# Five Toeplitz slots loaded in halves, with one slot over retired phase-1 buffers, five convolution banks, and the first y copy moved to the Vector engine

A Trainium2 kernel in raw Bass, reviewed for correctness before it was run.

## The reference

~~~python
import numpy as np
import jax
import jax.numpy as jnp
def _softmax(x, axis=-1):
    return jax.nn.softmax(x, axis=axis)
def _gelu(x):
    return jax.nn.gelu(x, approximate=True)
def _silu(x):
    return jax.nn.silu(x)
def _sigmoid(x):
    return jax.nn.sigmoid(x)
def _layernorm(x, axis=-1, eps=1e-05):
    m = jnp.mean(x, axis=axis, keepdims=True)
    v = jnp.var(x, axis=axis, keepdims=True)
    return (x - m) / jnp.sqrt(v + eps)
def _scatter_add(tgt, idx, src, axis=0):
    return tgt.at[idx].add(src)
def _segment_sum(src, seg, n):
    return jax.ops.segment_sum(src, seg, n)
kernel_name = 'mk_adaln_d1_jaxref_r8_5b7c06'
def setup_inputs(seed: int=0):
    np.random.seed(seed)
    _w = jnp.asarray
    def _L0_attn_setup():
        import jax, jax.numpy as jnp
        import numpy as np
        B, L, D, S, K, FF = (2, 512, 128, 16, 3, 336)
        EPS = 1e-06
        def rmsnorm(x, w):
            var = jnp.mean(x * x, axis=-1, keepdims=True)
            return x * jax.lax.rsqrt(var + EPS) * w
        key = jax.random.key(seed)
        ks = jax.random.split(key, 12)
        return {'u': jax.random.normal(ks[0], (B, L, D), jnp.float32), 'pre_norm_w': jnp.ones((D,), jnp.float32), 'in_proj_w': jax.random.normal(ks[1], (3 * D, D), jnp.float32) * D ** (-0.5), 'short_w': jax.random.normal(ks[2], (3 * D, 1, K), jnp.float32) * 0.3, 'short_b': jax.random.normal(ks[3], (3 * D,), jnp.float32) * 0.02, 'log_poles': -(jax.random.uniform(ks[4], (D, S, 1), jnp.float32) * 0.3 + 0.001), 'residues': jax.random.normal(ks[5], (D, S), jnp.float32) * S ** (-0.5), 'D_skip': jax.random.normal(ks[6], (D,), jnp.float32) * 0.02, 'out_proj_w': jax.random.normal(ks[7], (D, D), jnp.float32) * D ** (-0.5), 'post_norm_w': jnp.ones((D,), jnp.float32), 'l1_w': jax.random.normal(ks[8], (FF, D), jnp.float32) * D ** (-0.5), 'l2_w': jax.random.normal(ks[9], (FF, D), jnp.float32) * D ** (-0.5), 'l3_w': jax.random.normal(ks[10], (D, FF), jnp.float32) * FF ** (-0.5)}
    _L0_attn_in = _L0_attn_setup()
    def _L0_ffn_setup():
        import jax, jax.numpy as jnp
        import numpy as np
        D_MODEL = 128
        HIDDEN = 512
        N_ROUTING = 2
        key = jax.random.key(seed)
        ks = jax.random.split(key, 10)
        s = 0.02
        x = jax.random.normal(ks[0], (4, 512, D_MODEL), dtype=jnp.float32)
        gate_w = jax.random.normal(ks[1], (N_ROUTING, D_MODEL), dtype=jnp.float32) * s
        w1 = jax.random.normal(ks[2], (N_ROUTING, D_MODEL, HIDDEN), dtype=jnp.float32) * s
        b1 = jax.random.normal(ks[3], (N_ROUTING, HIDDEN), dtype=jnp.float32) * s
        w2 = jax.random.normal(ks[4], (N_ROUTING, HIDDEN, D_MODEL), dtype=jnp.float32) * s
        b2 = jax.random.normal(ks[5], (N_ROUTING, D_MODEL), dtype=jnp.float32) * s
        sw1 = jax.random.normal(ks[6], (D_MODEL, HIDDEN), dtype=jnp.float32) * s
        sb1 = jax.random.normal(ks[7], (HIDDEN,), dtype=jnp.float32) * s
        sw2 = jax.random.normal(ks[8], (HIDDEN, D_MODEL), dtype=jnp.float32) * s
        sb2 = jax.random.normal(ks[9], (D_MODEL,), dtype=jnp.float32) * s
        return {'x': x, 'gate_w': gate_w, 'w1': w1, 'b1': b1, 'w2': w2, 'b2': b2, 'sw1': sw1, 'sb1': sb1, 'sw2': sw2, 'sb2': sb2}
    _L0_ffn_in = _L0_ffn_setup()
    _L0_c = _w((lambda *s: np.random.randn(*s).astype(np.float32) * 0.05)(32, 128))
    _L0_wmod = _w((lambda *s: np.random.randn(*s).astype(np.float32) * 0.05)(128, 6 * 128) * 128 ** (-0.5))
    _d = {'L0_attn_u': _L0_attn_in['u'], 'L0_attn_pre_norm_w': _L0_attn_in['pre_norm_w'], 'L0_attn_in_proj_w': _L0_attn_in['in_proj_w'], 'L0_attn_short_w': _L0_attn_in['short_w'], 'L0_attn_short_b': _L0_attn_in['short_b'], 'L0_attn_log_poles': _L0_attn_in['log_poles'], 'L0_attn_residues': _L0_attn_in['residues'], 'L0_attn_D_skip': _L0_attn_in['D_skip'], 'L0_attn_out_proj_w': _L0_attn_in['out_proj_w'], 'L0_attn_post_norm_w': _L0_attn_in['post_norm_w'], 'L0_attn_l1_w': _L0_attn_in['l1_w'], 'L0_attn_l2_w': _L0_attn_in['l2_w'], 'L0_attn_l3_w': _L0_attn_in['l3_w'], 'L0_ffn_gate_w': _L0_ffn_in['gate_w'], 'L0_ffn_w1': _L0_ffn_in['w1'], 'L0_ffn_b1': _L0_ffn_in['b1'], 'L0_ffn_w2': _L0_ffn_in['w2'], 'L0_ffn_b2': _L0_ffn_in['b2'], 'L0_ffn_sw1': _L0_ffn_in['sw1'], 'L0_ffn_sb1': _L0_ffn_in['sb1'], 'L0_ffn_sw2': _L0_ffn_in['sw2'], 'L0_ffn_sb2': _L0_ffn_in['sb2'], 'L0_c': _L0_c, 'L0_wmod': _L0_wmod}
    _x0 = _d['L0_attn_u']
    _d['L0_attn_u'] = jax.random.normal(jax.random.fold_in(jax.random.key(seed), 1), (32, 256, 128), dtype=_x0.dtype)
    del _x0
    return _d
def reference(L0_attn_u, L0_attn_pre_norm_w, L0_attn_in_proj_w, L0_attn_short_w, L0_attn_short_b, L0_attn_log_poles, L0_attn_residues, L0_attn_D_skip, L0_attn_out_proj_w, L0_attn_post_norm_w, L0_attn_l1_w, L0_attn_l2_w, L0_attn_l3_w, L0_ffn_gate_w, L0_ffn_w1, L0_ffn_b1, L0_ffn_w2, L0_ffn_b2, L0_ffn_sw1, L0_ffn_sb1, L0_ffn_sw2, L0_ffn_sb2, L0_c, L0_wmod):
    def _L0_attn_ref(u, pre_norm_w, in_proj_w, short_w, short_b, log_poles, residues, D_skip, out_proj_w, post_norm_w, l1_w, l2_w, l3_w):
        import jax, jax.numpy as jnp
        import numpy as np
        B, L, D, S, K, FF = (2, 512, 128, 16, 3, 336)
        EPS = 1e-06
        def rmsnorm(x, w):
            var = jnp.mean(x * x, axis=-1, keepdims=True)
            return x * jax.lax.rsqrt(var + EPS) * w
        Lc = u.shape[1]
        z = rmsnorm(u, pre_norm_w) @ in_proj_w.T
        zc = z.transpose(0, 2, 1)
        z_pre = jax.lax.conv_general_dilated(zc, short_w, window_strides=(1,), padding=[(K - 1, 0)], dimension_numbers=('NCH', 'OIH', 'NCH'), feature_group_count=3 * D)
        z_pre = z_pre + short_b[None, :, None]
        x2, x1, v = jnp.split(z_pre, 3, axis=1)
        t = jnp.arange(Lc, dtype=jnp.float32)
        h = jnp.sum(residues[:, :, None] * jnp.exp(log_poles * t[None, None, :]), axis=1)
        xv = x1 * v
        n = 2 * Lc
        Xf = jnp.fft.rfft(xv, n=n)
        Hf = jnp.fft.rfft(h, n=n)
        yconv = jnp.fft.irfft(Xf * Hf[None], n=n)[..., :Lc]
        y = (yconv + xv * D_skip[None, :, None]) * x2
        y = y.transpose(0, 2, 1)
        y = y @ out_proj_w.T + u
        zm = rmsnorm(y, post_norm_w)
        mlp = jax.nn.gelu(zm @ l1_w.T) * (zm @ l2_w.T) @ l3_w.T
        return y + mlp
    def _L0_ffn_ref(x, gate_w, w1, b1, w2, b2, sw1, sb1, sw2, sb2):
        import jax, jax.numpy as jnp
        import numpy as np
        D_MODEL = 128
        HIDDEN = 512
        N_ROUTING = 2
        B, S, D = x.shape
        xf = x.reshape(-1, D)
        gate_scores = xf @ gate_w.T
        gate_probs = jax.nn.softmax(gate_scores, axis=-1)
        top1 = jnp.argmax(gate_probs, axis=-1)
        one_hot = jax.nn.one_hot(top1, N_ROUTING, dtype=xf.dtype)
        masked = xf[None, :, :] * one_hot.T[:, :, None]
        h = jax.nn.relu(jnp.einsum('end,edh->enh', masked, w1) + b1[:, None, :])
        expert_out = jnp.einsum('enh,ehd->end', h, w2) + b2[:, None, :]
        routing_output = expert_out.sum(axis=0)
        shared = jax.nn.relu(xf @ sw1 + sb1) @ sw2 + sb2
        return (routing_output + shared).reshape(B, S, D)
    x = L0_attn_u
    mod = (_silu(L0_c) @ L0_wmod).reshape(L0_c.shape[0], 6, 1, -1)
    sa, ca, ga, sb, cb, gb = (mod[:, 0], mod[:, 1], mod[:, 2], mod[:, 3], mod[:, 4], mod[:, 5])
    ga = (2 * (ga >= 0) - 1) * jnp.maximum(jnp.abs(ga), 0.25)
    gb = (2 * (gb >= 0) - 1) * jnp.maximum(jnp.abs(gb), 0.25)
    h = _layernorm(x, axis=-1) * (1 + ca) + sa
    x = x + ga * _L0_attn_ref(h, L0_attn_pre_norm_w, L0_attn_in_proj_w, L0_attn_short_w, L0_attn_short_b, L0_attn_log_poles, L0_attn_residues, L0_attn_D_skip, L0_attn_out_proj_w, L0_attn_post_norm_w, L0_attn_l1_w, L0_attn_l2_w, L0_attn_l3_w)
    h = _layernorm(x, axis=-1) * (1 + cb) + sb
    x = x + gb * _L0_ffn_ref(h, L0_ffn_gate_w, L0_ffn_w1, L0_ffn_b1, L0_ffn_w2, L0_ffn_b2, L0_ffn_sw1, L0_ffn_sb1, L0_ffn_sw2, L0_ffn_sb2)
    return x
_drawn_inputs = setup_inputs
def setup_inputs(seed=0):
    import zlib
    import numpy as np
    out = dict(_drawn_inputs(seed))
    spreads = {'L0_attn_pre_norm_w': (1.0, 0.2), 'L0_attn_post_norm_w': (1.0, 0.2)}
    factors = {'L0_attn_short_b': 6.381,
     'L0_attn_D_skip': 30.778,
     'L0_ffn_gate_w': 4.705,
     'L0_ffn_w1': 4.013,
     'L0_ffn_b1': 8.0,
     'L0_ffn_w2': 3.286,
     'L0_ffn_b2': 7.859,
     'L0_ffn_sw1': 4.058,
     'L0_ffn_sb1': 8.0,
     'L0_ffn_sw2': 3.283,
     'L0_ffn_sb2': 8.0}
    for name, (base, spread) in spreads.items():
        noise = np.random.default_rng([zlib.crc32(name.encode()), seed]).standard_normal(out[name].shape)
        drawn = base * np.exp(spread * noise) if base else spread * noise
        out[name] = jnp.asarray(drawn.astype(out[name].dtype))
    for name, factor in factors.items():
        out[name] = (out[name] * factor).astype(out[name].dtype)
    return out
~~~

## The kernel before

This version passed the check below.

Parts that the change does not touch are left out, as marked.

~~~python
from contextlib import ExitStack
import concourse.bass as bass
from concourse import mybir
F32 = mybir.dt.float32
F32R = mybir.dt.float32r
BF16 = mybir.dt.bfloat16
ALU = mybir.AluOpType
ACT = mybir.ActivationFunctionType
ds = bass.ds
P = 128
LN_EPS = 1e-5
RMS_EPS = 1e-6
TILES = 4
GT = TILES * P
def pack_columns(widths):
    at, out = 0, {}
    for name, w in widths:
        out[name] = (at, at + w)
        at += w
    return out, at
def setup_columns(batch, poles, length):
    return pack_columns([("cT", batch), ("residues", poles), ("log_poles", poles), ("d_skip", 1),
                         ("short_w", 9), ("short_b", 3), ("pre_w", 1), ("post_w", 1), ("gate", 2),
                         ("ident", P), ("time", length)])
def weight_columns(hidden):
    return pack_columns([("out", P), ("down", 3 * hidden), ("up_b", 3 * hidden // P)])
def split_columns(ff, hidden):
    return pack_columns([("l1", ff), ("l2", ff), ("up", 3 * hidden), ("gate", P)])
def adaln_block(nc, x, setup, wmod, win, weights, raw, l3w, rows, out, batch, length, poles, ff, hidden):
    TOK = batch * length
    NG = TOK // GT
    NT = TOK // P
    SEQ = GT // length
    FFC = 3
    FW = ff // FFC
    UP = 3 * hidden // P
    CG = 8
    NCG = P // CG
    PARTS = 3
    REG = PARTS * CG * NT
    HW = 3 * P
    SLOTS = 4
    assert length == 2 * P and ff % FFC == 0 and FW <= P and NCG % SLOTS == 0
    sc, setup_w = setup_columns(batch, poles, length)
    wc, weights_w = weight_columns(hidden)
    fc, split_w = split_columns(ff, hidden)
    raw_w = split_w - P
    MOD = 7
    with ExitStack() as ctx:
        def sb(name, shape, dt=F32):
            return ctx.enter_context(nc.sbuf_tensor(name, shape, dt))
        def sem(name):
            return ctx.enter_context(nc.semaphore(name))
        bank = [ctx.enter_context(nc.psum_tensor(f"bank{i}", [P, 512], F32)) for i in range(8)]
        filt_dram = nc.dram_tensor("filter_parts", [P, PARTS * HW], BF16)
        mod_dram = nc.dram_tensor("modulation", [batch, MOD * P], F32)
        cst = sb("cst", [P, setup_w - length])
        w_sb = sb("w_sb", [P, weights_w])
        l3_sb = sb("l3_sb", [FW, FFC * P])
        w_hi = sb("w_hi", [P, split_w], F32R)
        w_lo = sb("w_lo", [P, split_w], F32R)
        res = sb("res", [P, TOK])
        x2T = sb("x2T", [P, TOK])
        xv = sb("xv", [P, NCG * REG], BF16)
        y_all = xv[:, :].bitcast(F32)
        toep_w = CG * PARTS * 2 * P
        stats = sb("stats", [P, TILES * 6])
        mv = sb("mv", [P, TILES * 2])
        rstd = sb("rstd", [P, TILES])
        sumsq = sb("sumsq", [P, TILES])
        rms = sb("rms", [P, TILES])
        half = sb("half", [P, TILES])
        gate_diff = sb("gate_diff", [P, 1])
        with ExitStack() as early:
            def sb1(name, width, dt=F32):
                return early.enter_context(nc.sbuf_tensor(name, [P, width], dt))
            toep = sb1("toep", SLOTS * toep_w, BF16)
            win_x1 = sb1("win_x1", P)
            win_taps = sb1("win_taps", 6 * P)
            silu_c = sb1("silu_c", batch)
            mod1 = sb1("mod1", SEQ * 2 * P)
            hT = [sb1(f"hT{i}", GT) for i in range(2)]
            hnorm, acc1, accv, xvT, rest = (sb1(n, GT) for n in ("hnorm", "acc1", "accv", "xvT", "rest"))
        hid = sb("hid", [P, UP * GT])
        mlp = sb("mlp", [FW, FFC * GT])
        yx, y2, yc, xin, ffo, cent2 = (sb(n, [P, GT]) for n in ("yx", "y2", "yc", "xin", "ffo", "cent2"))
        znorm = hn2 = yx
        zT, h2T, h2T1, h2T0 = ([sb(f"{n}_{h}", [P, GT], F32R) for h in ("hi", "lo")] for n in ("zT", "h2T", "h2T1", "h2T0"))
        mod3 = sb("mod3", [P, SEQ * 4 * P])
        modg = sb("modg", [P, SEQ * P])
        junk2 = sb("junk2", [P, GT], BF16)
        def C(name):
            return cst[:, sc[name][0]:sc[name][1]]
        def W(name):
            return w_sb[:, wc[name][0]:wc[name][1]]
        ident = C("ident")
        P1_LAG = 4
        wmod_at = TOK - raw_w - 6 * P
        filt_at = wmod_at - 3 * length - PARTS * HW // 2
        filt, filt_r, time = (x2T[:, filt_at + i * length:filt_at + (i + 1) * length] for i in range(3))
        filt_p = x2T[:, wmod_at - PARTS * HW // 2:wmod_at].bitcast(BF16)
        assert filt_at >= GT
        decay = [y_all[:, i * length:(i + 1) * length] for i in range(poles)]
        mod_at = poles * length
        mod_sb = y_all[0:batch, mod_at:mod_at + MOD * P]
        bias2 = y_all[0:batch, mod_at + MOD * P:mod_at + (MOD + 3) * P]
        sign = y_all[0:batch, mod_at + (MOD + 3) * P:mod_at + (MOD + 5) * P]
        taps_row = y_all[:, mod_at + (MOD + 5) * P:mod_at + (MOD + 11) * P]
        win_sb = y_all[:, mod_at + (MOD + 11) * P:mod_at + (MOD + 14) * P]
        raw_sb = x2T[:, TOK - raw_w:TOK]
        wmod_sb = x2T[:, TOK - raw_w - 6 * P:TOK - raw_w]
        names = """setup_in time_in wmod_in win_in raw_in w_in x_in0 x_in1 x_in2 rows_in mod_out filt_out silu mod_mm mod_a mod_b mod_c mod_ready
        half_set decay_done filt_acc filt_zero filt_sum filt_d filt_1 filt_2 filt_3 filt_ready win_scaled w_hi_s w_lo_s gate_set
        mod1_in bn1 mvar1 veps1 rstd1_s cent_s h_s sumsq1_s meps1 rms1_s hnorm_s trh hT_s z_s zx2_s acc_s x2_s tap1 conv_s
        xvT_s trx xv1_s rest_s xv2_s rest_free
        conv_mm y_act y_dve
        yc_s trY yx_s up_mm up_act up_dve outp y2_s sumsq2 meps2 rms2 znorm_s trZ zT_hi zT_lo l3_mm xu_g xu_s ag_s xn_s
        bn2 mvar2 veps2 rstd2_s cent2_s h2_s trH h2T_hi h2T_lo router x1_s x0_s down_mm down_free addb fin
        xin_in mod3_in modg_in stored""".split()
        S = {n: sem(n) for n in names}
        toep_in = [sem(f"toep_in{i}") for i in range(SLOTS)]
        passed = {str(e.engine): sem(f"passed{i}") for i, e in enumerate((nc.scalar, nc.vector, nc.gpsimd))}
        block = ctx.enter_context(nc.Block())
        x_tok = x.rearrange("(t p) c -> p t c", p=P)
        xin3 = xin[:, :].rearrange("p (t c) -> p t c", c=P)
        out_tok = out.rearrange("(t p) c -> p t c", p=P)
        res3 = res[:, :].rearrange("p (t c) -> p t c", c=P)
        def hold(engine, name, value):
            engine.wait_ge(S[name], value)
            engine.sem_inc(passed[str(engine.engine)], 1)
        def tok(s, j):
            return res[:, ds(s * GT + j * P, P)]
        def group(s):
            return res[:, ds(s * GT, GT)]
        def by_channel(ap):
            return ap.rearrange("p (j g c) -> p g c j", j=TILES, c=CG)
        def packed(ap):
            return ap.rearrange("p (g c j) -> p g c j", j=TILES, c=CG)
        def xv_part(n, s):
            v = xv[:, :].rearrange("p (g q) -> p g q", q=REG)[:, :, n * CG * NT:(n + 1) * CG * NT]
            return v.rearrange("p g (c t) -> p g c t", t=NT)[:, :, :, ds(s * TILES, TILES)]
        def y_group(s):
            v = y_all.rearrange("p (g q) -> p g q", q=REG // 2)[:, :, 0:CG * NT]
            return v.rearrange("p g (c t) -> p g c t", t=NT)[:, :, :, ds(s * TILES, TILES)]
        def mod_rows(first, count, s):
            v = mod_dram.ap()[ds(s * SEQ, SEQ), first * P:(first + count) * P]
            return bass.AP(tensor=v.tensor, offset=v.offset, ap=[[0, P]] + [list(d) for d in v.ap])
        def mod_tile(t, row, rows, b):
            at = (b * rows + row) * P
            return t[:, at:at + P]
        def per_sequence(t, row, rows):
            v = t[:, :].rearrange("p (b r c) -> p b r c", b=SEQ, r=rows)[:, :, row:row + 1, :]
            return v.to_broadcast([P, SEQ, TILES // SEQ, P])
        def tiles(ap):
            return ap.rearrange("p (b q c) -> p b q c", b=SEQ, c=P)
        def phase1(engine, step, setup_part=None):
            for s in range(P1_LAG):
                step(s, s % 2)
                if setup_part:
                    setup_part(s)
            with engine.Fori(P1_LAG // 2, NG // 2) as h:
                step(h * 2, 0, True)
                step(h * 2 + 1, 1, True)
            for s in range(NG, NG + P1_LAG):
                step(s, s % 2)
        def z_bank(n, odd_step, lag):
            return bank[(1, 5)[(odd_step + lag) % 2] + n]
        def has(s, g_lag, loop):
            return loop or 0 <= s - g_lag < NG
        def phase3(engine, step):
            step(0, True, False)
            with engine.Fori(1, NG) as s:
                step(s, True, True)
            step(NG, False, True)
        KS = UP + 2 * FFC
        UB = bank[4:8]
        def up_filled(s, k):
            return s * KS - UP + k + 1
        def up_emptied(s, k):
            return s * (KS // 2) - UP // 2 + k // 2 + 1
        @block.sync
        def _(sp):
            def row_copies(dst, first, count, partitions):
                src = bass.AP(tensor=rows.tensor, offset=first * P, ap=[[0, partitions], [1, count * P]])
                sp.dma_start(dst, src).then_inc(S["rows_in"], 16)
            sp.dma_start(cst[:, :], setup[:, 0:setup_w - length]).then_inc(S["setup_in"], 16)
            sp.dma_start(wmod_sb, wmod).then_inc(S["wmod_in"], 16)
            sp.dma_start(time, setup[:, setup_w - length:]).then_inc(S["time_in"], 16)
            row_copies(bias2, 0, 3, batch)
            row_copies(taps_row, 3, 6, P)
            sp.dma_start(win_sb, win).then_inc(S["win_in"], 16)
            sp.dma_start(res3[:, 0:P1_LAG * TILES, :], x_tok[:, 0:P1_LAG * TILES, :]).then_inc(S["x_in0"], 16)
            sp.dma_start(raw_sb, raw).then_inc(S["raw_in"], 16)
            sp.wait_ge(S["mod_ready"], 1)
            sp.dma_start(mod_dram.ap(), mod_sb).then_inc(S["mod_out"], 16)
            sp.wait_ge(S["mod_out"], 16)
            sp.dma_start(mod1[:, :], mod_rows(0, 2, 0)).then_inc(S["mod1_in"], 16)
            def load_x(first, end, done):
                tiles_of = slice(first * TILES, end * TILES)
                sp.dma_start(res3[:, tiles_of, :], x_tok[:, tiles_of, :]).then_inc(S[done], 16)
            def load_mod1(s):
                sp.wait_ge(S["h_s"], s)
                sp.dma_start(mod1[:, :], mod_rows(0, 2, s)).then_inc(S["mod1_in"], 16)
            load_x(P1_LAG, 2 * P1_LAG, "x_in1")
            load_mod1(1)
            load_x(2 * P1_LAG, NG, "x_in2")
            load_mod1(2)
            sp.dma_start(w_sb[:, :], weights).then_inc(S["w_in"], 16)
            sp.dma_start(l3_sb[:, :], l3w).then_inc(S["w_in"], 16)
            sp.wait_ge(S["filt_ready"], 1)
            sp.dma_start(filt_dram.ap(), filt_p).then_inc(S["filt_out"], 16)
            load_mod1(3)
            sp.wait_ge(S["filt_out"], 16)
            def load_toeplitz(cg, slot):
                src = filt_dram.ap()[ds(cg * CG, CG), 0:1]
                rows = bass.AP(tensor=src.tensor, offset=src.offset, ap=[[1, P], [HW, CG * PARTS], [1, 2 * P]])
                dst = toep[:, slot * toep_w:(slot + 1) * toep_w].rearrange("p (r k) -> p r k", k=2 * P)
                sp.dma_start(dst, rows).then_inc(toep_in[slot], 16)
            for slot in range(SLOTS):
                load_mod1(P1_LAG + slot)
                load_toeplitz(slot, slot)
            with sp.Fori(P1_LAG + SLOTS, NG) as s:
                load_mod1(s)
            with sp.Fori(1, NCG // SLOTS) as r:
                for slot in range(SLOTS):
                    sp.wait_ge(S["conv_mm"], (r - 1) * SLOTS + slot + 1)
                    load_toeplitz(r * SLOTS + slot, slot)
            sp.wait_ge(S["conv_mm"], NCG)
            sp.dma_start(xin3, x_tok[:, 0:TILES, :]).then_inc(S["xin_in"], 16)
            sp.dma_start(mod3[:, :], mod_rows(2, 4, 0)).then_inc(S["mod3_in"], 16)
            def step(s, mixer, ffn, last=False):
                if mixer and not last:
                    sp.wait_ge(S["xn_s"], s + 1)
                    sp.dma_start(xin3, x_tok[:, ds((s + 1) * TILES, TILES), :]).then_inc(S["xin_in"], 16)
                    sp.wait_ge(S["addb"], s + 1)
                    sp.dma_start(mod3[:, :], mod_rows(2, 4, s + 1)).then_inc(S["mod3_in"], 16)
                if ffn:
                    sp.wait_ge(S["fin"], s)
                    sp.dma_start(out_tok[:, ds((s - 1) * TILES, TILES), :], res3[:, ds((s - 1) * TILES, TILES), :]).then_inc(S["stored"], 16)
                if mixer:
                    if ffn:
                        sp.wait_ge(S["down_free"], s + 1)
                    sp.dma_start(modg[:, :], mod_rows(6, 1, s)).then_inc(S["modg_in"], 16)
            step(0, True, False)
            with sp.Fori(1, NG - 1) as s:
                step(s, True, True)
            step(NG - 1, True, True, last=True)
            step(NG, False, True)
            sp.wait_ge(S["stored"], 16 * NG)
        @block.scalar
        def _(act):
            act.wait_ge(S["setup_in"], 16)
            act.activation(silu_c[:, :], C("cT"), ACT.Silu).then_inc(S["silu"], 1)
            act.wait_ge(S["time_in"], 16)
            for n in range(poles):
# ... lines 256 to 262 left out
            act.activation(w_hi[:, raw_w:], ident, ACT.Identity, scale=0.0, bias=gate_diff[:, :]).then_inc(S["w_hi_s"], 1)
            def step(s, odd, loop=False):
                if has(s, 2, loop):
                    hold(act, "rms1_s", s - 1)
# ... lines 267 to 271 left out
                if has(s, 2, loop):
                    act.wait_ge(S["trh"], s - 1)
                    act.activation(hT[odd][:, :], bank[0][:, :], ACT.Copy).then_inc(S["hT_s"], 1)
                if has(s, 1, loop):
                    hold(act, "h_s", s)
# ... lines 277 to 279 left out
                if has(s, 3, loop):
                    for n, (k, dst, scale) in enumerate(((1, acc1, C("short_w")[:, 5:6]), (2, accv, 1.0))):
                        hold(act, "z_s", (s - 3) * 2 + n + 1)
                        if has(s, 4, loop):
                            hold(act, "xvT_s", s - 3)
                        act.activation(dst[:, :], z_bank(n, odd, 3)[:, :], ACT.Identity, scale=scale,
                                       bias=C("short_b")[:, k:k + 1]).then_inc(S["acc_s"], 1)
                if has(s, 3, loop):
                    hold(act, "zx2_s", s - 2)
                    act.activation(x2T[:, ds((s - 3) * GT, GT)], bank[3][:, :], ACT.Identity,
                                   bias=C("short_b")[:, 0:1]).then_inc(S["x2_s"], 1)
                if has(s, 4, loop):
                    hold(act, "trx", s - 3)
                    act.activation(xv_part(0, s - 4), by_channel(bank[4][:, :]), ACT.Copy).then_inc(S["xv1_s"], 1)
            def setup_part(s):
                if s == P1_LAG - 1:
                    act.wait_ge(S["mod_out"], 16)
                    act.wait_ge(S["filt_out"], 16)
                    act.wait_ge(S["win_scaled"], 1)
                    act.wait_ge(S["w_lo_s"], 1)
            phase1(act, step, setup_part)
            def put(cg, b):
                hold(act, "conv_mm", cg + 1)
                act.activation(y_all[:, ds(cg * (REG // 2), CG * NT)], bank[4 + b][:, :], ACT.Copy).then_inc(S["y_act"], 1)
            act.sem_inc(S["y_act"], 1)
            with act.Fori(0, NCG // SLOTS) as r:
                for b in range(0, SLOTS, 2):
                    put(r * SLOTS + b, b)
            def relu(s, k):
                act.wait_ge(S["up_mm"], up_filled(s, k))
                act.activation(hid[:, k * GT:(k + 1) * GT], UB[k % 4][:, :], ACT.Relu,
                               bias=W("up_b")[:, k:k + 1]).then_inc(S["up_act"], 1)
            def step3(s, mixer, ffn):
                if ffn:
                    relu(s, 0)
                    relu(s, 2)
                if mixer:
                    act.wait_ge(S["y2_s"], s + 1)
                    for j in range(TILES):
                        i = act.activation(junk2[:, j * P:(j + 1) * P], y2[:, j * P:(j + 1) * P], ACT.Square, accum_out=sumsq[:, j:j + 1])
                    i.then_inc(S["sumsq2"], 1)
# ... lines 321 to 323 left out
                if mixer:
                    act.wait_ge(S["rms2"], s + 1)
                    for j in range(TILES):
                        i = act.activation(znorm[:, j * P:(j + 1) * P], y2[:, j * P:(j + 1) * P], ACT.Copy, scale=rms[:, j:j + 1])
                    i.then_inc(S["znorm_s"], 1)
                if ffn:
                    relu(s, 8)
                if mixer:
                    act.wait_ge(S["trZ"], s + 1)
                    act.activation(zT[0][:, :], bank[1][:, :], ACT.Copy).then_inc(S["zT_hi"], 1)
                if ffn:
                    relu(s, 10)
                if mixer:
                    for n in range(FFC):
                        k = UP + 2 * n
                        act.wait_ge(S["up_mm"], up_filled(s, k))
                        act.activation(mlp[:, n * GT:(n + 1) * GT], UB[k % 4][0:FW, :], ACT.Gelu_apprx_tanh).then_inc(S["up_act"], 1)
                    act.wait_ge(S["trH"], s + 1)
                    act.activation(h2T[0][:, :], bank[1][:, :], ACT.Copy).then_inc(S["h2T_hi"], 1)
            phase3(act, step3)
        @block.vector
        def _(dve):
# ... lines 346 to 409 left out
            def split_weights():
                dve.wait_ge(S["w_hi_s"], 1)
                dve.scalar_tensor_tensor(w_lo[:, 0:2 * ff], raw_sb[:, 0:2 * ff], C("post_w"), high[:, 0:2 * ff], ALU.mult, ALU.subtract)
                dve.scalar_tensor_tensor(w_lo[:, raw_w:], high[:, raw_w:], -1.0, gate_diff[:, :].to_broadcast([P, P]), ALU.mult, ALU.add)
                dve.tensor_tensor(w_lo[:, 2 * ff:raw_w], raw_sb[:, 2 * ff:], high[:, 2 * ff:raw_w], ALU.subtract).then_inc(S["w_lo_s"], 1)
            def normalise(s, dst, cent, rows, scale_row, shift_row, tag, rstd_tag):
                for j in range(TILES):
                    i = dve.scalar_tensor_tensor(cent(j), tok(s, j), mv[:, 2 * j:2 * j + 1],
# ... lines 418 to 427 left out
            def statistics(s, bn, mvar):
# ... lines 429 to 435 left out
                dve.wait_ge(S[mvar], s + 1)
            def step(s, odd, loop=False):
                if has(s, 0, loop):
                    dve.wait_ge(S["x_in0"], 16)
# ... lines 440 to 452 left out
                if has(s, 4, loop):
                    dve.wait_ge(S["xv1_s"], s - 3)
                    dve.wait_ge(S["rest_free"], s - 3)
                    dve.tensor_tensor(packed(rest[:, :]), by_channel(bank[4][:, :]), xv_part(0, s - 4),
                                      ALU.subtract).then_inc(S["rest_s"], 1)
                if has(s, 0, loop):
                    dve.wait_ge(S["mod1_in"], (s + 1) * 16)
                    normalise(s, lambda j: tok(s, j), lambda j: tok(s, j), mod1, (0, 2), (1, 2), "cent_s", "rstd1_s").then_inc(S["h_s"], 1)
            dve.sem_inc(S["rest_s"], 1)
            def setup_part(s):
                if s < 3:
                    (scale_win, split_filter, split_weights)[s]()
            phase1(dve, step, setup_part)
            def put(cg, b):
                dve.wait_ge(S["conv_mm"], cg + 1)
                dve.tensor_copy(y_all[:, ds(cg * (REG // 2), CG * NT)], bank[4 + b][:, :]).then_inc(S["y_dve"], 1)
            dve.sem_inc(S["y_dve"], 1)
            with dve.Fori(0, NCG // SLOTS) as r:
                for b in range(1, SLOTS, 2):
                    put(r * SLOTS + b, b)
            def relu(s, k):
                dve.wait_ge(S["up_mm"], up_filled(s, k))
                dve.tensor_scalar(hid[:, k * GT:(k + 1) * GT], UB[k % 4][:, :], W("up_b")[:, k:k + 1], 0.0,
                                  ALU.add, ALU.max).then_inc(S["up_dve"], 1)
            def low_part(parts, src, done):
                dve.tensor_tensor(parts[1][:, :], src, parts[0][:, :].bitcast(F32), ALU.subtract).then_inc(S[done], 1)
            def step3(s, mixer, ffn):
                if mixer:
                    dve.wait_ge(S["trY"], s + 1)
                    dve.tensor_tensor(yx[:, :], bank[0][:, :], x2T[:, ds(s * GT, GT)], ALU.mult).then_inc(S["yx_s"], 1)
                if ffn:
                    dve.wait_ge(S["router"], s)
                    for h in range(2):
# ... lines 486 to 499 left out
                if mixer:
                    for n in range(FFC):
# ... lines 502 to 504 left out
                        m = mlp[:, n * GT:(n + 1) * GT]
                        dve.tensor_tensor(m, UB[k % 4][0:FW, :], m, ALU.mult).then_inc(S["up_dve"], 1)
                    dve.wait_ge(S["l3_mm"], s + 1)
                    dve.wait_ge(S["xu_s"], s + 1)
# ... lines 509 to 524 left out
        def _(pool):
            pool.sem_inc(S["rest_free"], 1)
            pool.memset(filt_p, 0.0).then_inc(S["filt_zero"], 1)
            pool.memset(half[:, :], -0.5).then_inc(S["half_set"], 1)
            pool.wait_ge(S["half_set"], 1)
            pool.wait_ge(S["mod_out"], 16)
            def inverse_root(dst, src, mul, eps, mid, done, n):
                pool.tensor_scalar(dst, src, mul, eps, ALU.mult, ALU.add).then_inc(S[mid], 1)
                pool.wait_ge(S[mid], n)
                pool.tensor_tensor(dst, dst, half[:, :], ALU.pow).then_inc(S[done], 1)
            var = mv[:, :].rearrange("p (j k) -> p j k", k=2)[:, :, 1]
            def step(s, odd, loop=False):
                if has(s, 0, loop):
                    hold(pool, "mvar1", s + 1)
# ... lines 539 to 541 left out
                if has(s, 1, loop):
                    hold(pool, "sumsq1_s", s)
                    if has(s, 2, loop):
                        hold(pool, "hnorm_s", s - 1)
                    inverse_root(rms[:, :], sumsq[:, :], 1.0 / P, RMS_EPS, "meps1", "rms1_s", s)
                if has(s, 3, loop):
                    pool.wait_ge(S["conv_s"], s - 2)
                    pool.wait_ge(S["acc_s"], (s - 2) * 2)
                    if has(s, 4, loop):
                        pool.wait_ge(S["trx"], s - 3)
                    a, v, dst = (t[:, :].rearrange("p (j t) -> p j t", t=P) for t in (acc1, accv, xvT))
                    pool.tensor_tensor(dst[:, :, ::-1], a, v, ALU.mult).then_inc(S["xvT_s"], 1)
                if has(s, 4, loop):
                    pool.wait_ge(S["rest_s"], s - 2)
                    pool.tensor_copy(xv_part(1, s - 4), packed(rest[:, :])).then_inc(S["xv2_s"], 1)
                    pool.wait_ge(S["xv2_s"], s - 3)
                    pool.tensor_tensor(xv_part(2, s - 4), packed(rest[:, :]), xv_part(1, s - 4), ALU.subtract).then_inc(S["rest_free"], 1)
            phase1(pool, step)
            def copy_y(s):
                pool.tensor_copy(by_channel(yc[:, :]), y_group(s)).then_inc(S["yc_s"], 1)
            pool.wait_ge(S["y_act"], NCG // 2 + 1)
            pool.wait_ge(S["y_dve"], NCG // 2 + 1)
            copy_y(0)
            def finish(g):
                pool.wait_ge(S["down_free"], g + 2)
                pool.wait_ge(S["addb"], g + 1)
                pool.tensor_tensor(group(g), group(g), ffo[:, :], ALU.add).then_inc(S["fin"], 1)
            def step3(s, mixer, ffn, done=False, last=False):
                if ffn:
                    pool.wait_ge(S["x1_s"], s)
                    for h in range(2):
                        i = pool.tensor_tensor(h2T0[h][:, :], h2T[h][:, :].bitcast(F32), h2T1[h][:, :].bitcast(F32), ALU.subtract)
                    i.then_inc(S["x0_s"], 1)
                if done:
                    finish(s - 2)
                if mixer:
                    hold(pool, "sumsq2", s + 1)
                    inverse_root(rms[:, :], sumsq[:, :], 1.0 / P, RMS_EPS, "meps2", "rms2", s + 1)
                    pool.wait_ge(S["mod3_in"], (s + 1) * 16)
                    pool.wait_ge(S["xin_in"], (s + 1) * 16)
                    pool.tensor_tensor(tiles(cent2[:, :]), tiles(y2[:, :]), per_sequence(mod3, 0, 4), ALU.mult).then_inc(S["xu_g"], 1)
                    pool.wait_ge(S["xu_g"], s + 1)
                    pool.tensor_tensor(xin[:, :], xin[:, :], cent2[:, :], ALU.add).then_inc(S["xu_s"], 1)
                    if not last:
                        pool.wait_ge(S["trY"], s + 1)
                        copy_y(s + 1)
                    hold(pool, "mvar2", s + 1)
                    inverse_root(rstd[:, :], var, 1.0, LN_EPS, "veps2", "rstd2_s", s + 1)
                    pool.wait_ge(S["h2_s"], s + 1)
                    for j in range(TILES):
                        i = pool.tensor_tensor(tok(s, j), tok(s, j), mod_tile(mod3, 3, 4, j * P // length), ALU.add)
                    i.then_inc(S["addb"], 1)
            step3(0, True, False)
            step3(1, True, True)
            with pool.Fori(2, NG - 1) as s:
                step3(s, True, True, done=True)
            step3(NG - 1, True, True, done=True, last=True)
            step3(NG, False, True, done=True)
            finish(NG - 1)
        @block.tensor
        def _(pe):
            pe.wait_ge(S["silu"], 1)
            pe.wait_ge(S["wmod_in"], 16)
            pe.matmul(bank[5][0:batch, :], silu_c[:, :], wmod_sb[:, 0:512], start=True, stop=True)
            pe.matmul(bank[6][0:batch, 0:256], silu_c[:, :], wmod_sb[:, 512:768], start=True, stop=True).then_inc(S["mod_mm"], 1)
            pe.wait_ge(S["win_scaled"], 1)
            def transposes(dst, src):
                for j in range(TILES):
                    i = pe.transpose(dst[:, j * P:(j + 1) * P], src[:, j * P:(j + 1) * P], ident)
                return i
            def by_sequence(ap):
                return ap.rearrange("p (b t) -> p b t", t=length)
            def with_taps(dst, h, first):
                for lag in range(3):
                    at = (first + 2 - lag) * P
# ... lines 617 to 619 left out
                return i
            def step(s, odd, loop=False):
                if has(s, 2, loop):
                    pe.wait_ge(S["hnorm_s"], s - 1)
                    if has(s, 3, loop):
                        pe.wait_ge(S["hT_s"], s - 2)
                    transposes(bank[0], hnorm).then_inc(S["trh"], 1)
                if has(s, 4, loop):
                    pe.wait_ge(S["xvT_s"], s - 3)
                    pe.wait_ge(S["rest_s"], s - 3)
                    transposes(bank[4], xvT).then_inc(S["trx"], 1)
                if has(s, 3, loop):
                    if has(s, 4, loop):
                        pe.wait_ge(S["x2_s"], s - 3)
                    with_taps(bank[3], hT[1 - odd], 0).then_inc(S["zx2_s"], 1)
                if has(s, 2, loop):
                    pe.wait_ge(S["hT_s"], s - 1)
                    if has(s, 4, loop):
                        pe.wait_ge(S["conv_s"], s - 3)
                    pe.matmul(z_bank(0, odd, 2)[:, :], win_x1[:, :], hT[odd][:, :], start=True, stop=True).then_inc(S["z_s"], 1)
                    if has(s, 4, loop):
                        pe.wait_ge(S["acc_s"], (s - 3) * 2)
                    with_taps(z_bank(1, odd, 2), hT[odd], 3).then_inc(S["z_s"], 1)
            phase1(pe, step)
            pe.wait_ge(S["rest_free"], NG + 1)
            with pe.Fori(0, NCG // SLOTS) as r:
                for slot in range(SLOTS):
                    pe.wait_ge(toep_in[slot], (r + 1) * 16)
                    if slot % 2 == 0:
                        pe.wait_ge(S["y_act"], r * 2 + slot // 2 + 1)
                    else:
                        pe.wait_ge(S["y_dve"], r * 2 + slot // 2 + 1)
                    dst = bank[4 + slot][:, :].rearrange("p (c b h) -> p c b h", c=CG, h=2)
                    for c in range(CG):
                        T = toep[:, slot * toep_w + c * PARTS * 2 * P:slot * toep_w + (c + 1) * PARTS * 2 * P]
                        first = True
                        for part_t in range(PARTS):
                            for part_x in range(PARTS - part_t):
                                at_x = (r * SLOTS + slot) * REG + part_x * CG * NT + c * NT
                                last = part_t == PARTS - 1
                                rows = xv[:, ds(at_x, NT)].rearrange("p (b h) -> p b h", h=2)
                                t0 = part_t * 2 * P
                                pe.matmul(dst[:, c, :, :], T[:, t0:t0 + P], rows, start=first, stop=False,
                                          skip_group_check=True)
                                i = pe.matmul(dst[:, c, :, 1], T[:, t0 + P:t0 + 2 * P], rows[:, :, 0], start=False,
                                              stop=last, skip_group_check=True)
                                first = False
                    i.then_inc(S["conv_mm"], 1)
            pe.wait_ge(S["w_lo_s"], 1)
            pe.wait_ge(S["w_in"], 32)
            def up_free(s, k):
                before = (s, k - 4) if k >= 4 else (s - 1, KS - 2 + k if k < 2 else KS - 6 + k)
                if isinstance(s, int) and s == 0 and k - 4 < UP:
                    return
                pe.wait_ge(S["up_act" if k % 2 == 0 else "up_dve"], up_emptied(*before))
            def split_matmul(dst, column, width, src):
                for w, x, first, last in ((w_hi, src[0], True, False), (w_hi, src[1], False, False), (w_lo, src[0], False, True)):
                    i = pe.matmul(dst, w[:, column:column + width], x[:, :], start=first, stop=last)
                return i
            def up(s, k, src):
                up_free(s, k)
                split_matmul(UB[k % 4][:, :], fc["up"][0] + k * P, P, src).then_inc(S["up_mm"], 1)
            def down(tile, chunks, done=False):
                for n in chunks:
                    i = pe.matmul(bank[3][:, tile * P:(tile + 1) * P], hid[:, n * GT + tile * P:n * GT + (tile + 1) * P],
                                  W("down")[:, n * P:(n + 1) * P], start=n == 0, stop=n == UP - 1)
                if done:
                    i.then_inc(S["down_mm"], 1)
            def step3(s, mixer, ffn):
                if mixer:
                    pe.wait_ge(S["yc_s"], s + 1)
                    transposes(bank[0], yc).then_inc(S["trY"], 1)
                if ffn:
                    pe.wait_ge(S["h2T_hi"], s)
# ... lines 694 to 721 left out
                if mixer:
                    pe.wait_ge(S["zT_hi"], s + 1)
                    pe.wait_ge(S["zT_lo"], s + 1)
                    for k in range(UP, KS):
                        n, name = (k - UP) // 2, ("l1", "l2")[(k - UP) % 2]
                        up_free(s, k)
                        split_matmul(UB[k % 4][0:FW, :], fc[name][0] + n * FW, FW, zT).then_inc(S["up_mm"], 1)
                if ffn:
                    pe.wait_ge(S["up_act"], up_emptied(s, UP - 2))
# ... lines 731 to 750 left out
def kernel(**inputs):
# ... lines 752 to 758 left out
    f = np.float32
    def chunks(w, rows):
        return w.reshape(-1, rows, w.shape[-1]).transpose(1, 0, 2).reshape(rows, -1)
    setup = np.concatenate([
# ... lines 763 to 779 left out
    aps = {k: nc.dram_tensor(k, v.shape, mybir.dt.from_np(v.dtype), kind="ExternalInput").ap() for k, v in arrays.items()}
    out = nc.dram_tensor("out", (batch * length, d), F32, kind="ExternalOutput").ap()
# ... lines 782 to 786 left out
~~~

## The change

The change deepens the long-convolution pipeline from four Toeplitz slots to five and loads each slot as two half-group DMAs, so that a half can be refilled as soon as its four channels are done. The fifth slot is placed in SBUF over buffers that only phase 1 uses and is loaded once phase 1 has finished with them. Bank 3 joins the convolution banks, and group 15 is peeled after three rounds of five. The first `copy_y` moves from GpSimd to the Vector engine so that phase 3 starts sooner, and the first `xin` and `mod3` loads no longer wait for the last group.

~~~diff
--- before.py
+++ after.py
@@ -38,10 +38,13 @@
     NCG = P // CG
     PARTS = 3
     REG = PARTS * CG * NT
     HW = 3 * P
-    SLOTS = 4
-    assert length == 2 * P and ff % FFC == 0 and FW <= P and NCG % SLOTS == 0
+    SLOTS = 5
+    EARLY = SLOTS - 1
+    HALF = CG // 2
+    LAST = NCG - 1
+    assert length == 2 * P and ff % FFC == 0 and FW <= P and NCG % SLOTS == 1
     sc, setup_w = setup_columns(batch, poles, length)
     wc, weights_w = weight_columns(hidden)
     fc, split_w = split_columns(ff, hidden)
     raw_w = split_w - P
@@ -62,9 +65,9 @@
         res = sb("res", [P, TOK])
         x2T = sb("x2T", [P, TOK])
         xv = sb("xv", [P, NCG * REG], BF16)
         y_all = xv[:, :].bitcast(F32)
-        toep_w = CG * PARTS * 2 * P
+        half_w = HALF * PARTS * 2 * P
         stats = sb("stats", [P, TILES * 6])
         mv = sb("mv", [P, TILES * 2])
         rstd = sb("rstd", [P, TILES])
         sumsq = sb("sumsq", [P, TILES])
@@ -73,15 +76,19 @@
         gate_diff = sb("gate_diff", [P, 1])
         with ExitStack() as early:
             def sb1(name, width, dt=F32):
                 return early.enter_context(nc.sbuf_tensor(name, [P, width], dt))
-            toep = sb1("toep", SLOTS * toep_w, BF16)
-            win_x1 = sb1("win_x1", P)
-            win_taps = sb1("win_taps", 6 * P)
-            silu_c = sb1("silu_c", batch)
-            mod1 = sb1("mod1", SEQ * 2 * P)
-            hT = [sb1(f"hT{i}", GT) for i in range(2)]
-            hnorm, acc1, accv, xvT, rest = (sb1(n, GT) for n in ("hnorm", "acc1", "accv", "xvT", "rest"))
+            toep_early = sb1("toep_early", EARLY * 2 * half_w, BF16)
+            with ExitStack() as phase1_only:
+                def sb0(name, width, dt=F32):
+                    return phase1_only.enter_context(nc.sbuf_tensor(name, [P, width], dt))
+                win_x1 = sb0("win_x1", P)
+                win_taps = sb0("win_taps", 6 * P)
+                silu_c = sb0("silu_c", batch)
+                mod1 = sb0("mod1", SEQ * 2 * P)
+                hT = [sb0(f"hT{i}", GT) for i in range(2)]
+                hnorm, acc1, accv, xvT, rest = (sb0(n, GT) for n in ("hnorm", "acc1", "accv", "xvT", "rest"))
+            toep_late = sb1("toep_late", 2 * half_w, BF16)
         hid = sb("hid", [P, UP * GT])
         mlp = sb("mlp", [FW, FFC * GT])
         yx, y2, yc, xin, ffo, cent2 = (sb(n, [P, GT]) for n in ("yx", "y2", "yc", "xin", "ffo", "cent2"))
         znorm = hn2 = yx
@@ -117,10 +124,13 @@
         yc_s trY yx_s up_mm up_act up_dve outp y2_s sumsq2 meps2 rms2 znorm_s trZ zT_hi zT_lo l3_mm xu_g xu_s ag_s xn_s
         bn2 mvar2 veps2 rstd2_s cent2_s h2_s trH h2T_hi h2T_lo router x1_s x0_s down_mm down_free addb fin
         xin_in mod3_in modg_in stored""".split()
         S = {n: sem(n) for n in names}
-        toep_in = [sem(f"toep_in{i}") for i in range(SLOTS)]
+        toep_in = [sem(f"toep_in{i}") for i in range(2 * SLOTS)]
         passed = {str(e.engine): sem(f"passed{i}") for i, e in enumerate((nc.scalar, nc.vector, nc.gpsimd))}
+        def toeplitz_half(i):
+            t, at = (toep_early, i) if i < 2 * EARLY else (toep_late, i - 2 * EARLY)
+            return t[:, at * half_w:(at + 1) * half_w]
         block = ctx.enter_context(nc.Block())
         x_tok = x.rearrange("(t p) c -> p t c", p=P)
         xin3 = xin[:, :].rearrange("p (t c) -> p t c", c=P)
         out_tok = out.rearrange("(t p) c -> p t c", p=P)
@@ -171,8 +181,15 @@
             step(0, True, False)
             with engine.Fori(1, NG) as s:
                 step(s, True, True)
             step(NG, False, True)
+        CB = bank[3:8]
+        Y_ACT, Y_DVE = (SLOTS + 1) // 2, SLOTS // 2
+        def all_y(engine):
+            engine.wait_ge(S["y_act"], NCG // SLOTS * Y_ACT + 2)
+            engine.wait_ge(S["y_dve"], NCG // SLOTS * Y_DVE + 1)
+        def copy_y(engine, s):
+            engine.tensor_copy(by_channel(yc[:, :]), y_group(s)).then_inc(S["yc_s"], 1)
         KS = UP + 2 * FFC
         UB = bank[4:8]
         def up_filled(s, k):
             return s * KS - UP + k + 1
@@ -210,23 +227,32 @@
             sp.wait_ge(S["filt_ready"], 1)
             sp.dma_start(filt_dram.ap(), filt_p).then_inc(S["filt_out"], 16)
             load_mod1(3)
             sp.wait_ge(S["filt_out"], 16)
-            def load_toeplitz(cg, slot):
-                src = filt_dram.ap()[ds(cg * CG, CG), 0:1]
-                rows = bass.AP(tensor=src.tensor, offset=src.offset, ap=[[1, P], [HW, CG * PARTS], [1, 2 * P]])
-                dst = toep[:, slot * toep_w:(slot + 1) * toep_w].rearrange("p (r k) -> p r k", k=2 * P)
-                sp.dma_start(dst, rows).then_inc(toep_in[slot], 16)
-            for slot in range(SLOTS):
+            def load_toeplitz(cg, slot, half):
+                src = filt_dram.ap()[ds(cg * CG + half * HALF, HALF), 0:1]
+                rows = bass.AP(tensor=src.tensor, offset=src.offset, ap=[[1, P], [HW, HALF * PARTS], [1, 2 * P]])
+                dst = toeplitz_half(2 * slot + half).rearrange("p (r k) -> p r k", k=2 * P)
+                sp.dma_start(dst, rows).then_inc(toep_in[2 * slot + half], 16)
+            for slot in range(EARLY):
                 load_mod1(P1_LAG + slot)
-                load_toeplitz(slot, slot)
-            with sp.Fori(P1_LAG + SLOTS, NG) as s:
+                for h in range(2):
+                    load_toeplitz(slot, slot, h)
+            with sp.Fori(P1_LAG + EARLY, NG) as s:
                 load_mod1(s)
+            sp.wait_ge(S["zx2_s"], NG)
+            sp.wait_ge(S["xvT_s"], NG)
+            for h in range(2):
+                load_toeplitz(EARLY, EARLY, h)
+            def refill(r, slot):
+                for h in range(2):
+                    sp.wait_ge(S["conv_mm"], ((r - 1) * SLOTS + slot) * 2 + h + 1)
+                    load_toeplitz(r * SLOTS + slot, slot, h)
             with sp.Fori(1, NCG // SLOTS) as r:
                 for slot in range(SLOTS):
-                    sp.wait_ge(S["conv_mm"], (r - 1) * SLOTS + slot + 1)
-                    load_toeplitz(r * SLOTS + slot, slot)
-            sp.wait_ge(S["conv_mm"], NCG)
+                    refill(r, slot)
+            refill(NCG // SLOTS, 0)
+            sp.wait_ge(S["conv_mm"], 2 * LAST)
             sp.dma_start(xin3, x_tok[:, 0:TILES, :]).then_inc(S["xin_in"], 16)
             sp.dma_start(mod3[:, :], mod_rows(2, 4, 0)).then_inc(S["mod3_in"], 16)
             def step(s, mixer, ffn, last=False):
                 if mixer and not last:
@@ -298,14 +324,15 @@
                     act.wait_ge(S["win_scaled"], 1)
                     act.wait_ge(S["w_lo_s"], 1)
             phase1(act, step, setup_part)
             def put(cg, b):
-                hold(act, "conv_mm", cg + 1)
-                act.activation(y_all[:, ds(cg * (REG // 2), CG * NT)], bank[4 + b][:, :], ACT.Copy).then_inc(S["y_act"], 1)
+                hold(act, "conv_mm", 2 * (cg + 1))
+                act.activation(y_all[:, ds(cg * (REG // 2), CG * NT)], CB[b][:, :], ACT.Copy).then_inc(S["y_act"], 1)
             act.sem_inc(S["y_act"], 1)
             with act.Fori(0, NCG // SLOTS) as r:
                 for b in range(0, SLOTS, 2):
                     put(r * SLOTS + b, b)
+            put(LAST, 0)
             def relu(s, k):
                 act.wait_ge(S["up_mm"], up_filled(s, k))
                 act.activation(hid[:, k * GT:(k + 1) * GT], UB[k % 4][:, :], ACT.Relu,
                                bias=W("up_b")[:, k:k + 1]).then_inc(S["up_act"], 1)
@@ -463,14 +490,16 @@
                 if s < 3:
                     (scale_win, split_filter, split_weights)[s]()
             phase1(dve, step, setup_part)
             def put(cg, b):
-                dve.wait_ge(S["conv_mm"], cg + 1)
-                dve.tensor_copy(y_all[:, ds(cg * (REG // 2), CG * NT)], bank[4 + b][:, :]).then_inc(S["y_dve"], 1)
+                dve.wait_ge(S["conv_mm"], 2 * (cg + 1))
+                dve.tensor_copy(y_all[:, ds(cg * (REG // 2), CG * NT)], CB[b][:, :]).then_inc(S["y_dve"], 1)
             dve.sem_inc(S["y_dve"], 1)
             with dve.Fori(0, NCG // SLOTS) as r:
                 for b in range(1, SLOTS, 2):
                     put(r * SLOTS + b, b)
+            all_y(dve)
+            copy_y(dve, 0)
             def relu(s, k):
                 dve.wait_ge(S["up_mm"], up_filled(s, k))
                 dve.tensor_scalar(hid[:, k * GT:(k + 1) * GT], UB[k % 4][:, :], W("up_b")[:, k:k + 1], 0.0,
                                   ALU.add, ALU.max).then_inc(S["up_dve"], 1)
@@ -556,13 +585,8 @@
                     pool.tensor_copy(xv_part(1, s - 4), packed(rest[:, :])).then_inc(S["xv2_s"], 1)
                     pool.wait_ge(S["xv2_s"], s - 3)
                     pool.tensor_tensor(xv_part(2, s - 4), packed(rest[:, :]), xv_part(1, s - 4), ALU.subtract).then_inc(S["rest_free"], 1)
             phase1(pool, step)
-            def copy_y(s):
-                pool.tensor_copy(by_channel(yc[:, :]), y_group(s)).then_inc(S["yc_s"], 1)
-            pool.wait_ge(S["y_act"], NCG // 2 + 1)
-            pool.wait_ge(S["y_dve"], NCG // 2 + 1)
-            copy_y(0)
             def finish(g):
                 pool.wait_ge(S["down_free"], g + 2)
                 pool.wait_ge(S["addb"], g + 1)
                 pool.tensor_tensor(group(g), group(g), ffo[:, :], ALU.add).then_inc(S["fin"], 1)
@@ -582,10 +606,12 @@
                     pool.tensor_tensor(tiles(cent2[:, :]), tiles(y2[:, :]), per_sequence(mod3, 0, 4), ALU.mult).then_inc(S["xu_g"], 1)
                     pool.wait_ge(S["xu_g"], s + 1)
                     pool.tensor_tensor(xin[:, :], xin[:, :], cent2[:, :], ALU.add).then_inc(S["xu_s"], 1)
                     if not last:
+                        if isinstance(s, int) and s == 0:
+                            all_y(pool)
                         pool.wait_ge(S["trY"], s + 1)
-                        copy_y(s + 1)
+                        copy_y(pool, s + 1)
                     hold(pool, "mvar2", s + 1)
                     inverse_root(rstd[:, :], var, 1.0, LN_EPS, "veps2", "rstd2_s", s + 1)
                     pool.wait_ge(S["h2_s"], s + 1)
                     for j in range(TILES):
@@ -641,31 +667,37 @@
                         pe.wait_ge(S["acc_s"], (s - 3) * 2)
                     with_taps(z_bank(1, odd, 2), hT[odd], 3).then_inc(S["z_s"], 1)
             phase1(pe, step)
             pe.wait_ge(S["rest_free"], NG + 1)
+            pe.wait_ge(S["x2_s"], NG)
+            def convolve(r, slot):
+                if slot % 2 == 0:
+                    pe.wait_ge(S["y_act"], r * Y_ACT + slot // 2 + 1)
+                else:
+                    pe.wait_ge(S["y_dve"], r * Y_DVE + slot // 2 + 1)
+                dst = CB[slot][:, :].rearrange("p (c b h) -> p c b h", c=CG, h=2)
+                for c in range(CG):
+                    if c % HALF == 0:
+                        pe.wait_ge(toep_in[2 * slot + c // HALF], (r + 1) * 16)
+                    T = toeplitz_half(2 * slot + c // HALF)
+                    first = True
+                    for part_t in range(PARTS):
+                        for part_x in range(PARTS - part_t):
+                            at_x = (r * SLOTS + slot) * REG + part_x * CG * NT + c * NT
+                            last = part_t == PARTS - 1
+                            rows = xv[:, ds(at_x, NT)].rearrange("p (b h) -> p b h", h=2)
+                            t0 = ((c % HALF) * PARTS + part_t) * 2 * P
+                            pe.matmul(dst[:, c, :, :], T[:, t0:t0 + P], rows, start=first, stop=False,
+                                      skip_group_check=True)
+                            i = pe.matmul(dst[:, c, :, 1], T[:, t0 + P:t0 + 2 * P], rows[:, :, 0], start=False,
+                                          stop=last, skip_group_check=True)
+                            first = False
+                    if c % HALF == HALF - 1:
+                        i.then_inc(S["conv_mm"], 1)
             with pe.Fori(0, NCG // SLOTS) as r:
                 for slot in range(SLOTS):
-                    pe.wait_ge(toep_in[slot], (r + 1) * 16)
-                    if slot % 2 == 0:
-                        pe.wait_ge(S["y_act"], r * 2 + slot // 2 + 1)
-                    else:
-                        pe.wait_ge(S["y_dve"], r * 2 + slot // 2 + 1)
-                    dst = bank[4 + slot][:, :].rearrange("p (c b h) -> p c b h", c=CG, h=2)
-                    for c in range(CG):
-                        T = toep[:, slot * toep_w + c * PARTS * 2 * P:slot * toep_w + (c + 1) * PARTS * 2 * P]
-                        first = True
-                        for part_t in range(PARTS):
-                            for part_x in range(PARTS - part_t):
-                                at_x = (r * SLOTS + slot) * REG + part_x * CG * NT + c * NT
-                                last = part_t == PARTS - 1
-                                rows = xv[:, ds(at_x, NT)].rearrange("p (b h) -> p b h", h=2)
-                                t0 = part_t * 2 * P
-                                pe.matmul(dst[:, c, :, :], T[:, t0:t0 + P], rows, start=first, stop=False,
-                                          skip_group_check=True)
-                                i = pe.matmul(dst[:, c, :, 1], T[:, t0 + P:t0 + 2 * P], rows[:, :, 0], start=False,
-                                              stop=last, skip_group_check=True)
-                                first = False
-                    i.then_inc(S["conv_mm"], 1)
+                    convolve(r, slot)
+            convolve(NCG // SLOTS, 0)
             pe.wait_ge(S["w_lo_s"], 1)
             pe.wait_ge(S["w_in"], 32)
             def up_free(s, k):
                 before = (s, k - 4) if k >= 4 else (s - 1, KS - 2 + k if k < 2 else KS - 6 + k)
~~~

## The check

The check is the build for the chip, then a run in the instruction-level simulator with its race detector on. The run must end, and the outputs must be finite and agree with the reference within bounds. The ways it can end:

A. it passes
B. a data race: two accesses to the same memory (SBUF, PSUM or DRAM) that nothing orders, a PSUM bank conflict among them
C. a semaphore race: a wait that different increments can meet, or an increment or clear that is not ordered with a wait and can change what the wait sees
D. deadlock or hang: instructions wait on each other for ever, whether the build finds the cycle, the simulator stops, or the run times out
E. NaN or inf turns up in an output or on the way
F. wrong values: finite, but they differ from the reference by more than the check allows
G. a read of memory that was never written or still holds another tile's data, or an access out of bounds
H. the build refuses the kernel: no space, an operand or instruction that the hardware rules do not allow, or a check of the builder such as low-precision accumulation
I. the chip stops the program with an error

## The review, before the run

The shapes give NG=16, NCG=16 and three rounds of five groups, with group 15 peeled.

**Overlay of `toep_late` (deserves the least trust).** Byte offsets are per partition from the start of the early region.
- `toep_early` takes 0–49152. The phase-1 buffers run from 49152 to 69248. `toep_late` takes 49152–61440.
- It therefore covers `win_x1`, `win_taps`, `silu_c`, `mod1`, both `hT`, `hnorm` and the first 96 floats of `acc1`.
- SP loads it after `sp.wait_ge(S["zx2_s"], NG)` and `sp.wait_ge(S["xvT_s"], NG)`.
- The last zx2 matmul is in PE step NG+2. The last z matmuls and `hnorm` transposes are in step NG+1, so PE's reads of the windows, `hT` and `hnorm` are over.
- DVE's last read of `mod1` raises `h_s` to 16. ScalarE holds on that before the chain `hnorm_s`, `trh`, `hT_s`, `zx2_s`.
- `acc1` is last read by the Pool multiply that raises `xvT_s`, after `conv_s` and `acc_s`.
- Every overlaid buffer is covered. Peak SBUF is unchanged, since 12288 bytes fit in the 20096 released.

**Early phase-3 loads.** `sp.wait_ge(S["conv_mm"], 2 * LAST)` is 30, so groups 0–14 are complete.
- `xin` lies at 36864, in slot 3 (last group 13).
- `mod3` lies at 59392–63488, over slot 4 (last group 14), `hnorm`, `acc1` and `accv`. The two SP waits above already retired the last three.
- Group 15 reads only slot 0, at 0–12288. Nothing loaded early touches it.

**Refills.** The wait is `((r - 1) * SLOTS + slot) * 2 + h + 1`.
- PE increments `conv_mm` at c=3 and c=7, so this is exactly the end of that half's previous use.
- The peeled refill waits for 21 and 22, the halves of group 10, which is slot 0 of round 2.
- Each half has its own semaphore and one load in flight. Slot 0 reaches 64, matching `(r + 1) * 16` at r=3.

**Indexing.** A half holds 4·3·256 = 3072 columns. `t0 = ((c % HALF) * PARTS + part_t) * 2 * P` matches the 12 rows that the DMA writes. The largest `at_x + NT` is 24576, the width of `xv`.

**PSUM.** Bank 3 held the x2 projection. `pe.wait_ge(S["x2_s"], NG)` orders ScalarE's last read of it.
- Banks 4–6 are covered through `rest_free`, as before.
- For reuse in round r, evacuation needs `y_act` 3r+b//2−1, and PE waits for 3r+b//2+1. For DVE it needs 2r+b//2 and PE waits for 2r+b//2+1.
- These waits are stricter than necessary but name only earlier puts, so there is no cycle. Group 15 waits for `y_act` 10, which is 1+9.
- Phase 3 writes no bank before `yc_s` reaches 1, which follows every evacuation.
- Channel groups within a bank still run one after another, so `start` clears no open sum.

**Totals.** `y_act` ends at 1+9+1 = 11 and `y_dve` at 1+6 = 7. `all_y` waits for exactly those. DVE also waits on its own semaphore before it reads `y_all`.

**`yc` and `yc_s`.** Two engines now increment `yc_s`. DVE makes the first increment. PE then transposes and raises `trY`, and Pool waits for `trY` before each later copy. Each increment is ordered against each wait, and so are the buffer writes. Losing Pool's initial wait is harmless: it next holds on `sumsq2`, which lies downstream of the first y copy.

**Deadlock.** The late load depends only on phase 1, whose `mod1` loads are all issued earlier in SP order. PE waits for nothing that SP issues behind a later PE increment.

**Build.** Six more semaphores give 113 named here, below the 256 on the core, of which some are reserved. DVE already handles access patterns of the shape used in `copy_y`. Register use in the larger loops is the small unknown.

**Numerics.** The matmul order and operands per channel are unchanged, and the moved copy is fp32 to fp32.

Chances: A 88%, B 4%, C 2%, D 1%, E 0.5%, F 1.5%, G 1%, H 1.5%, I 0.5%.

Forecast: A

## The result

The version passed the check.

## Which parts matter

Each of these was run through the same check:

- the change without its part at lines 467 to 473 (from `dve.wait_ge(S["conv_mm"], cg + 1)`) of the kernel before: produced NaN or inf ("NonfiniteError: xv has 20 nan elements, 0.244140625%")

## Why

The version passed the build, the simulator and the race detector. One run with a part left out bears on the explanation; the rest below is argument from the code.

**The DVE copy-out.** `y_all` is `xv` viewed as fp32, so `put` writes its results over the inputs of the convolution. For group `cg` it writes `CG * NT` = 512 words. That is the first 1024 of the group's `REG` = 1536 bf16 elements, parts 0 and 1 of its input. The write must come after every matmul of that group. PE now increments `conv_mm` twice per group, so the right wait is `2 * (cg + 1)`.

The run that kept the old DVE lines waited for `cg + 1` and read `bank[4 + b]`. For group 1 that wait is 2, which PE reaches when group 0 ends and before group 1 is done. DVE can then overwrite group 1's input with fp32 words.

The reported figure fits. The 20 elements are 0.244140625% of 8192, which is one `[128, 64]` operand `xv[:, ds(at_x, NT)]`. Half of such an operand would be low halves of fp32 words. Taken as evenly spread bits, about 4096/256 = 16 of those decode as a bf16 NaN or inf.

The message does not name the group. The part also held the bank index and the first `copy_y`, so the run does not separate them. The omitted `copy_y(dve, 0)` supplies the first `yc_s`. Without it alone PE would stop at its first `yc_s` wait (not run).

**The overlay.** `toep_late` spans bytes 49152–61440 of the early region, from `win_x1` to the first 96 floats of `acc1`. SP waits for `zx2_s` and `xvT_s` to reach `NG`. The first follows PE's last use of the windows, `hT` and `hnorm`, and through `h_s` the last read of `mod1`. The second follows Pool's last read of `acc1`. With the `zx2_s` wait alone, nothing in these lines would order the load after the `acc1` reads (not run).

**The refills.** `((r - 1) * SLOTS + slot) * 2 + h + 1` names the end of that half's previous use. The peeled refill waits for 21 and 22, the halves of group 10. Each half has its own semaphore and one load in flight. Slot 0 reaches 64 for group 15, which is `(r + 1) * 16` at r = 3.

**Early phase-3 loads.** The wait `2 * LAST` is 30, so groups 0–14 are done. `xin` lies in slot 3, last used by group 13. `mod3` overlaps slot 4, last used by group 14, and retired phase-1 buffers. Group 15 reads slot 0 only. Had the wait stayed at `NCG` = 16, it would have added nothing to SP's wait for 22 in the peeled refill just before it. Groups 0–10 would have been done, while slots 3 and 4 still had groups 13 and 14 to serve (not run).

**PSUM.** Reuse of a bank in round r needs `y_act` 3r+b//2−1 or `y_dve` 2r+b//2. PE waits for more in each case, and only for earlier puts. Bank 3 is guarded by `pe.wait_ge(S["x2_s"], NG)`. Whether `rest_free` alone would have satisfied the detector there is not settled (not run).

**Totals and `yc_s`.** `y_act` ends at 11 and `y_dve` at 7, the values in `all_y`. DVE makes the first `yc_s` increment and Pool the later ones, each after a `trY` that follows the increment before it.

## On a chip

No chip run is shown, so the gain from the fifth slot is not tested by this pass. The Trainium skill's page "PSUM — Partial Sum Buffer" says that two engines on one bank and quadrant at once raise an error and spoil data, so the bank handovers through `conv_mm`, `y_act`, `y_dve` and `x2_s` must hold under real timing as well; for that only the code and the simulator's detector speak.

## The review in hindsight

The forecast was right. What decided it was working the waits out as numbers: 21 and 22 for the peeled refill, 30 for the early loads, 64 for slot 0, 11 and 7 for the totals, and the byte range of `toep_late` against each phase-1 buffer.

There is one real gap. The review treats `put` only as an evacuation of PSUM ("For reuse in round r, evacuation needs `y_act` 3r+b//2−1"). It never says that `put` writes over `xv`, nor checks the new `2 * (cg + 1)` as the guard of the inputs.

The line `y_all = xv[:, :].bitcast(F32)` shows the alias. The one part that was tested by omission failed in `xv`. The place named as least trusted, the overlay, was exercised by the passing run, but no run left out one of its waits.

## What to carry to other kernels

When a semaphore changes from one increment per group to two, recompute every wait on it. With the old DVE lines kept, the old count for group 1 is met a group early, and for DVE's later groups earlier still. Where a result is written over its own input through a bitcast, the consumer's wait guards the input as well as the result, so check it against the last matmul that reads that group. Give each in-flight slot its own semaphore, as the Trainium skill's page "DMA: Bandwidth & Descriptors" advises; here each half slot has one.
